# A change to a kernel

A Trainium2 kernel in Tile for eight cores. Each change is traced through the code before it is run; then its result is given, and at the end why.

## The reference

~~~python
import numpy as np
import jax
import jax.numpy as jnp
def _softmax(x, axis=-1):
    return jax.nn.softmax(x, axis=axis)
def _gelu(x):
    return jax.nn.gelu(x, approximate=True)
def _silu(x):
    return jax.nn.silu(x)
def _sigmoid(x):
    return jax.nn.sigmoid(x)
def _layernorm(x, axis=-1, eps=1e-05):
    m = jnp.mean(x, axis=axis, keepdims=True)
    v = jnp.var(x, axis=axis, keepdims=True)
    return (x - m) / jnp.sqrt(v + eps)
def _scatter_add(tgt, idx, src, axis=0):
    return tgt.at[idx].add(src)
def _segment_sum(src, seg, n):
    return jax.ops.segment_sum(src, seg, n)
kernel_name = 'mk_rec_standalone_d1_rec_r8_2b2dd8'
def setup_float32(seed: int=0):
    np.random.seed(seed)
    _w = jnp.asarray
    def _rec_inputs():
        import jax
        import jax.numpy as jnp
        _rk = jax.random.key(0)
        r_features = jax.random.uniform(jax.random.fold_in(_rk, 1), (1024, 2, 5128), jnp.float32, 0.0, 1)
        r_stm = 0.00782532 + 1.00527 * jax.random.normal(jax.random.fold_in(_rk, 2), (1024, 2, 1), jnp.float32)
        return (r_features, r_stm)
    r_features, r_stm = _rec_inputs()
    def _L0_rec_setup():
        import jax, jax.numpy as jnp
        import numpy as np
        B, P, NUM_FEATURES, M = (512, 2, 5128, 512)
        key = jax.random.key(0)
        ks = jax.random.split(key, 8)
        return {'features': jax.random.uniform(ks[0], (B, P, NUM_FEATURES), dtype=jnp.float32), 'stm': jax.random.normal(ks[1], (B, P, 1), dtype=jnp.float32), 'W_ft': jax.random.normal(ks[2], (M, NUM_FEATURES), dtype=jnp.float32) * 0.01, 'b_ft': jax.random.normal(ks[3], (M,), dtype=jnp.float32) * 0.01, 'W1': jax.random.normal(ks[4], (32, 2 * M), dtype=jnp.float32) * 0.05, 'b1': jax.random.normal(ks[5], (32,), dtype=jnp.float32) * 0.05, 'W2': jax.random.normal(ks[6], (1, 32), dtype=jnp.float32) * 0.1, 'b2': jax.random.normal(ks[7], (1,), dtype=jnp.float32) * 0.1}
    _L0_rec_all = _L0_rec_setup()
    _L0_rec_in = {k: v for k, v in _L0_rec_all.items() if k in ('W_ft', 'b_ft', 'W1', 'b1', 'W2', 'b2')}
    del _L0_rec_all
    return {'r_features': r_features, 'r_stm': r_stm, 'L0_rec_W_ft': _L0_rec_in['W_ft'], 'L0_rec_b_ft': _L0_rec_in['b_ft'], 'L0_rec_W1': _L0_rec_in['W1'], 'L0_rec_b1': _L0_rec_in['b1'], 'L0_rec_W2': _L0_rec_in['W2'], 'L0_rec_b2': _L0_rec_in['b2']}
def reference_float32(r_features, r_stm, L0_rec_W_ft, L0_rec_b_ft, L0_rec_W1, L0_rec_b1, L0_rec_W2, L0_rec_b2):
    import jax
    import jax.numpy as jnp
    def _L0_rec_ref(features, stm, W_ft, b_ft, W1, b1, W2, b2):
        import jax, jax.numpy as jnp
        import numpy as np
        B, P, NUM_FEATURES, M = (512, 2, 5128, 512)
        w = jnp.einsum('bpf,mf->bpm', features, W_ft) + b_ft
        accumulator = stm * w
        l1_x = jnp.clip(accumulator, 0.0, 1.0).reshape(features.shape[0], -1)
        l2_x = jnp.clip(l1_x @ W1.T + b1, 0.0, 1.0)
        return l2_x @ W2.T + b2
    y = _L0_rec_ref(r_features, r_stm, L0_rec_W_ft, L0_rec_b_ft, L0_rec_W1, L0_rec_b1, L0_rec_W2, L0_rec_b2)
    return y
_drawn_inputs = setup_float32
def setup_float32(seed=0):
    import zlib
    import numpy as np
    out = dict(_drawn_inputs(seed))
    spreads = {}
    factors = {'L0_rec_b_ft': 2.797}
    for name, (base, spread) in spreads.items():
        noise = np.random.default_rng([zlib.crc32(name.encode()), seed]).standard_normal(out[name].shape)
        drawn = base * np.exp(spread * noise) if base else spread * noise
        out[name] = jnp.asarray(drawn.astype(out[name].dtype))
    for name, factor in factors.items():
        out[name] = (out[name] * factor).astype(out[name].dtype)
    return out
def setup_inputs():
    return {k: jnp.asarray(v).astype(jnp.bfloat16) for k, v in setup_float32(0).items()}
def reference(**inputs):
    out = reference_float32(**{k: v.astype(jnp.float32) for k, v in inputs.items()})
    return jax.tree.map(lambda v: v.astype(jnp.bfloat16), out)
~~~

## The kernel

This version passes the check below.

~~~python
from concourse import bass, mybir
from concourse.replica_groups import get_hbm_peer
ALU = mybir.AluOpType
AF = mybir.ActivationFunctionType
BF = mybir.dt.bfloat16
F32 = mybir.dt.float32
ET = mybir.EngineType
HALF = 256
K = 2564
KS = 256
KREM = 4
BLK = 64
KQ = (K - KS - KREM) // 4
CHUNKS = (4, 5)
WPARTS = ((0, 1), (1, 1), (2, 2)), ((0, 2), (2, 2))
def input_shard_spec():
    pair = ("core_a", "core_b")
    return {"r_features": (pair, None, "hbm"), "r_stm": (pair, None, None), "L0_rec_W_ft": (None, "hbm")}
def kernel(tc, ins, outs):
    nc = tc.nc
    F = ins["r_features"][:, :, :].rearrange("b p k -> (b p) k")
    W = ins["L0_rec_W_ft"]
    Wg = W[:, :].rearrange("(g r) k -> r g k", r=32)
    W1 = ins["L0_rec_W1"]
    with tc.sbuf_pool(name="sb", bufs=1) as sb, tc.psum_pool(name="ps", bufs=1) as ps:
        accs = [ps.tile([128, 2, HALF], F32, name=f"accs{h}") for h in range(2)]
        acck = [ps.tile([128, HALF], F32, name=f"acck{m}") for m in range(4)]
        tps = [ps.tile([128, HALF], F32, name=f"tps{i}") for i in range(2)]
        last_k = [acck[3][:, 0:128], tps[1][:, 0:128]]
        warm = sb.tile([128, 512], BF, name="warm")
        ident = sb.tile([128, 128], BF, name="ident")
        wn = sb.tile([128, 4, 256], BF, name="wn")
        fn = sb.tile([128, 4, 256], BF, name="fn")
        wnT = [[sb.tile([128, 256], BF, name=f"wnT{h}_{k}") for k in range(2)] for h in range(2)]
        fnT = [sb.tile([128, 2, 256], BF, name=f"fnT{k}") for k in range(2)]
        XF, XW, TF, TW = [], [], [], []
        for c, nb in enumerate(CHUNKS):
            spans = [(b, min(2, nb - b)) for b in range(0, nb, 2)]
            XF.append([sb.tile([128, 8, nb * BLK], BF, name=f"xf{c}_{h}") for h in range(2)])
            XW.append({(m, t): sb.tile([128, 4 * t, nb * BLK], BF, name=f"xw{c}_{m}") for m, t in WPARTS[c]})
            TF.append([[(b, n, sb.tile([128, n, 256, 2], BF, name=f"tf{c}_{h}_{b}")) for b, n in spans] for h in range(2)])
            TW.append([[(b, n, sb.tile([128, n, 128, 2], BF, name=f"tw{c}_{m}_{b}")) for b, n in (spans if c == 0 and m < 3 or m == 0 else [(0, nb)])] for m in range(4)])
        xr = sb.tile([32, 32, 32], BF, name="xr")
        tr0 = sb.tile([32, 1024], BF, name="tr0")
        tr = sb.tile([128, 1024], BF, name="tr")
        TS = [sb.tile([128, n, 256, 2], BF, name=f"ts{b}") for b, n, _ in TF[1][1]]
        x1 = sb.tile([128, 8, 32], BF, name="x1")
        t1 = sb.tile([128, 8, 32], BF, name="t1")
        stmb = sb.tile([128, HALF], BF, name="stmb")
        b1r = sb.tile([1, 32], BF, name="b1r")
        ones = sb.tile([1, 128], BF, name="ones")
        scr = sb.tile([1, 128], BF, name="scr")
        w2b = sb.tile([128, 33], BF, name="w2b")
        send = sb.tile([128, 4, HALF], BF, name="send")
        recvs = [sb.tile([128, HALF], BF, name=f"recvs{i}") for i in range(2)]
        recv = sb.tile([128, 4, HALF], BF, name="recv")
        z = [sb.tile([128, HALF], F32, name=f"z{m}") for m in range(4)]
        u = [send[:, 0, :]] + [sb.tile([128, HALF], BF, name=f"u{m}")[:] for m in range(1, 4)]
        l1x = [sb.tile([128, HALF], BF, name=f"l1x{m}") for m in range(4)]
        l2 = sb.tile([128, 33], BF, name="l2")
        prod = sb.tile([128, 33], BF, name="prod")
        col = sb.tile([128, 32], BF, name="col")
        mine = sb.tile([128, 32], BF, name="mine")
        every = sb.tile([4, 8, 32], BF, name="every")
        l1ps = tps[0][:, 0:32]
        order = {ET.PE, ET.DVE, ET.SP, ET.Activation}
        with (
            tc.collective(replica_groups=[list(range(8))], shared_outs=[recv[:], every[:]], sems=2) as cc,
            tc.manual_schedule(engines=order),
            nc.allow_non_contiguous_dma(reason="small parameter loads"),
        ):
            got, done = cc.sems
            nc.vector.memset(warm[:], 0.0)
            nc.gpsimd.memset(ident[:], 1.0)
            nc.gpsimd.affine_select(out=ident[:], in_=ident[:], compare_op=ALU.is_equal, fill=0.0, base=0,
                                    pattern=[[-1, 128]], channel_multiplier=1)
            nc.vector.memset(xr[:], 0.0)
            nc.vector.memset(tr[:], 0.5)
            def load_w(eng, c, part, c0, n, qs=range(4)):
                m, t = part
                for q in qs:
                    s = KS + KQ * q + c0
                    eng.dma_start(out=XW[c][part][32 * q:32 * q + 32, :, :], in_=Wg[:, 4 * m:4 * (m + t), s:s + n])
            def load_f(c, h, c0, n):
                src = F[bass.ds(offs[h], HALF), :].rearrange("(g r) k -> r g k", r=32)
                for q in range(4):
                    s = KS + KQ * q + c0
                    nc.sync.dma_start(out=XF[c][h][32 * q:32 * q + 32, :, :], in_=src[:, :, s:s + n])
            def natural(x):
                return x[:, 0:256].rearrange("(t p) k -> p t k", p=128)
            for t in range(2):
                nc.scalar.dma_start(out=fn[:, 2 * t:2 * t + 2, :], in_=natural(F[256 * t:256 * t + 256, :]))
            nc.scalar.dma_start(out=wn[:], in_=natural(W))
            vpar = nc.vector.snap(nc.vector.partition_id() % 2)
            slots = [nc.vector.snap(256 - vpar * 256), nc.vector.snap(vpar * 256)]
            n = CHUNKS[0] * BLK
            par = nc.sync.snap(nc.sync.partition_id() % 2)
            offs = [nc.sync.snap(HALF - par * HALF), nc.sync.snap(par * HALF)]
            load_w(nc.scalar, 0, (0, 1), 0, n, (2, 3))
            nc.scalar.copy(scr[:], ident[0:1, :])
            for part in WPARTS[0][:2]:
                load_w(nc.gpsimd, 0, part, 0, n, (0, 1))
            nc.gpsimd.dma_start(out=tr[:].rearrange("(q r) n -> q r n", q=4)[:, KREM, 512:1024],
                                in_=ins["L0_rec_b_ft"][:].unsqueeze(0).to_broadcast([4, 512]))
            nc.gpsimd.memset(ones[:], 1.0)
            nc.gpsimd.memset(l2[:], 1.0)
            nc.gpsimd.memset(col[:], 0.0)
            load_f(0, 0, 0, n)
            load_w(nc.sync, 0, (1, 1), 0, n, (2, 3))
            load_w(nc.sync, 0, (2, 2), 0, n)
            load_f(0, 1, 0, n)
            c0, n = n, CHUNKS[1] * BLK
            load_f(1, 0, c0, n)
            stm = ins["r_stm"][:, :, :].rearrange("b p o -> o (b p)")
            for part in WPARTS[1]:
                load_w(nc.sync, 1, part, c0, n)
                if part[0] == 0:
                    nc.sync.dma_start(out=stmb[:], in_=stm[:, bass.ds(offs[1], HALF)].to_broadcast([128, HALF]))
            load_f(1, 1, c0, n)
            nc.sync.dma_start(out=b1r[:], in_=ins["L0_rec_b1"][:].unsqueeze(0))
            nc.sync.dma_start(out=w2b[:, 0:32], in_=ins["L0_rec_W2"][:, :].to_broadcast([128, 32]))
            nc.sync.dma_start(out=w2b[:, 32:33], in_=ins["L0_rec_b2"][:].unsqueeze(1).to_broadcast([128, 1]))
            started = [set(), set()]
            def mm_s(m, lhsT, rhs):
                h = m // 2
                nc.tensor.matmul(accs[h][:, m % 2, :], lhsT=lhsT, rhs=rhs, start=not started[0] & {h}, stop=False, skip_group_check=True)
                started[0].add(h)
            def mm_k(m, lhsT, rhs, last=False):
                if m == 3:
                    for i, acc in enumerate(last_k):
                        nc.tensor.matmul(acc, lhsT=lhsT, rhs=rhs[:, 128 * i:128 * i + 128], start=m not in started[1], stop=last, skip_group_check=True)
                    started[1].add(m)
                    return
                nc.tensor.matmul(acck[m][:], lhsT=lhsT, rhs=rhs, start=m not in started[1], stop=last, skip_group_check=True)
                started[1].add(m)
            def flip_pe(banks, src, h, dsts):
                for kt in range(2):
                    off = 256 * kt if len(banks) == 1 else 0
                    out = banks[kt % len(banks)].bitcast(BF)[:, off:off + 256]
                    for t in range(2):
                        nc.tensor.transpose(out[:, 128 * t:128 * t + 128], src[:, 2 * h + t, 128 * kt:128 * kt + 128], ident[:])
                    if len(banks) == 2:
                        nc.vector.tensor_copy(dsts[kt], out)
                if len(banks) == 1:
                    for kt in range(2):
                        nc.vector.tensor_copy(dsts[kt], banks[0].bitcast(BF)[:, 256 * kt:256 * kt + 256])
            def flip_w(banks, h):
                flip_pe(banks, wn, h, [t[:] for t in wnT[h]])
            def flip_f(banks, h):
                flip_pe(banks, fn, h, [t[:].rearrange("p s r -> p (s r)")[:, bass.ds(slots[h], 256)] for t in fnT])
            def idle(n):
                for i in range(n):
                    nc.tensor.matmul(acck[3][:], lhsT=warm[:, 0:128], rhs=warm[:, 0:256], start=True, stop=True)
            def flip(dst, src, b, n):
                s = src[:, :, b * BLK:(b + n) * BLK].bitcast(F32).rearrange("p g (b r) -> p b g r", b=n)
                d = dst[:].rearrange("p b n two -> p b (n two)").bitcast(F32).rearrange("p b (g r) -> p b g r", r=32)
                nc.vector.transpose(d, s)
            def mm_nat(mm, h, m):
                for kt in range(2):
                    mm(m, wnT[m // 2][kt][:, 128 * (m % 2):128 * (m % 2) + 128], fnT[kt][:, h, :])
            def flips_w(c, m, spans=slice(None)):
                (first, t), = [p for p in WPARTS[c] if p[0] <= m < p[0] + p[1]]
                flips(TW[c][m][spans], XW[c][first, t][:, 4 * (m - first):4 * (m - first) + 4, :])
            def flips(dst, src):
                for b, n, t in dst:
                    flip(t, src, b, n)
            idle(9)
            flip_f([t[:] for t in acck[0:2]], 0)
            flip_f([t[:] for t in acck[2:4]], 1)
            flip_w([t[:] for t in tps], 0)
            flip_w([accs[1][:].rearrange("p a b -> p (a b)")], 1)
            for mm, h in ((mm_s, 0), (mm_k, 1)):
                for m in range(4):
                    mm_nat(mm, h, m)
            def block(tiles, b):
                return next(t[:, b - b0] for b0, n, t in tiles if b0 <= b < b0 + n)
            def bulk(mm, c, h, ms, end=False, scaled=False):
                for m in ms:
                    for b in range(CHUNKS[c]):
                        tf = TS[b // 2][:, b % 2] if scaled else block(TF[c][h], b)
                        tw = block(TW[c][m], b)
                        for e in range(2):
                            kw = {"last": True} if end and (b + 1, e) == (CHUNKS[c], 1) else {}
                            mm(m, tw[:, :, e], tf[:, :, e], **kw)
            def rem(mm, h, m, q):
                lo, hi = 32 * q, 32 * q + KREM + 1
                mm(m, tr[lo:hi, 512 + 128 * m:640 + 128 * m], tr[lo:hi, 256 * h:256 * h + 256])
            flips_w(0, 0)
            flips(TF[0][0], XF[0][0])
            for m in range(1, 4):
                flips_w(0, m)
            flips(TF[0][1], XF[0][1])
            nc.gpsimd.tensor_copy(xr[:, 0:32:16, 0], TW[0][1][0][2][0:32, 0, 0:2, 0])
            for src, g in ((F, 0), (W, 16)):
                nc.gpsimd.dma_start(out=xr[:, g:g + 16, 0:KREM], in_=src[:, K - KREM:K].rearrange("(g r) k -> r g k", r=32))
            for h in range(2):
                nc.vector.transpose(tr0[:, bass.ds(slots[h], 256)], xr[:, 8 * h:8 * h + 8, :].rearrange("p g k -> p (g k)"))
            nc.vector.transpose(tr0[:, 512:1024], xr[:, 16:32, :].rearrange("p g k -> p (g k)"))
            for q in range(4):
                f, w = q // 2, 2 + q % 2
                copy = nc.scalar.copy if q < 2 else nc.vector.tensor_copy
                copy(*(t.rearrange("p (b c) -> p b c", b=4)[:, f:w + 1:w - f, :] for t in (tr[32 * q:32 * q + KREM, :], tr0[0:KREM, :])))
            bulk(mm_s, 0, 0, range(4))
            bulk(mm_k, 0, 1, range(4))
            for i in range(2):
                rem(mm_s, 0, i, 0)
                rem(mm_s, 0, 2 + i, 1)
                rem(mm_k, 1, i, 2)
                rem(mm_k, 1, 2 + i, 3)
            cols = [slice(0, 128), slice(128, 256)]
            flips(TF[1][0], XF[1][0])
            nc.gpsimd.tensor_copy(x1[:, 0, 0:2], TF[1][0][0][2][:, 0, 0, :])
            for q in range(4):
                nc.gpsimd.dma_start(out=x1[32 * q:32 * q + 32, :, :], in_=W1[:, :].rearrange("j (t f) -> j t f", t=8)[:, :, 32 * q:32 * q + 32])
            for m in range(2):
                flips_w(1, m)
            nc.vector.tensor_tensor(acck[2][:], acck[2][:], stmb[:], op=ALU.mult)
            flips_w(1, 2)
            for acc, c in zip(last_k, cols):
                nc.vector.tensor_tensor(acc, acc, stmb[:, c], op=ALU.mult)
            flips_w(1, 3)
            nc.vector.transpose(t1[:].rearrange("p t j -> p (t j)"), x1[:].rearrange("p t j -> p (t j)"))
            flips(TF[1][1], XF[1][1])
            for (b, n, tf), ts in zip(TF[1][1], TS):
                eng = nc.vector if n == 2 else nc.gpsimd
                eng.tensor_tensor(ts[:], tf[:], stmb[:].unsqueeze(1).unsqueeze(3).to_broadcast([128, n, 256, 2]), op=ALU.mult)
            for h in range(2):
                bulk(mm_s, 1, 0, (2 * h, 2 * h + 1))
                nc.scalar.copy(send[:, 2 * h:2 * h + 2, :], accs[h][:, :, :])
            for arm in tc.SwitchCoreId([ET.Pool], n=128):
                peer = get_hbm_peer(arm.pa)
                cc.remote_dma(recv[:], send[:], remote_sem=got, pid=peer.peer_pid, routing_id=peer.peer_routing_id,
                              dma_engine_mask=peer.peer_dma_mask)
            def l1mm(m, last=False):
                for p in range(2):
                    nc.tensor.matmul(l1ps, lhsT=l1x[m][:].rearrange("f (b p) -> f p b", p=2)[:, p, :], rhs=t1[:, 4 * p + m, :],
                                     start=False, stop=last and p == 1)
            def clip(out, x):
                nc.vector.tensor_scalar(out, x, 0.0, 1.0, op0=ALU.max, op1=ALU.min)
            for m in range(3):
                bulk(mm_k, 1, 1, (m,), end=True, scaled=m > 1)
                if m == 0:
                    cc.wait_inc(got, 16, acquire=[recv[:]])
                    for i in (1, 0):
                        nc.gpsimd.tensor_tensor(recvs[i][:], recv[:, 2 + i, :], stmb[:], op=ALU.mult)
                    for acc, c in zip(last_k, cols):
                        nc.vector.tensor_tensor(acc, acc, recvs[1][:, c], op=ALU.add)
                if m < 2:
                    eng = nc.vector if m else nc.gpsimd
                    nc.vector.tensor_tensor(z[m][:], acck[m][:], recv[:, m, :], op=ALU.add)
                    eng.tensor_tensor(u[m], z[m][:], stmb[:], op=ALU.mult)
                    if m:
                        clip(l1x[m][:], u[m])
                else:
                    nc.vector.tensor_tensor(u[m], acck[m][:], recvs[0][:], op=ALU.add)
            for i, (acc, c) in enumerate(zip(last_k, cols)):
                for b in range(CHUNKS[1]):
                    tw = block(TW[1][3], b)
                    for e in range(2):
                        nc.tensor.matmul(acc, lhsT=tw[:, :, e], rhs=TS[b // 2][:, b % 2, c, e], start=False,
                                         stop=(b + 1, e) == (CHUNKS[1], 1), skip_group_check=True)
                clip(l1x[3][:, c], acc)
                if i == 0:
                    clip(l1x[2][:], u[2])
                    clip(l1x[0][:], u[0])
            nc.tensor.matmul(l1ps, lhsT=ones[:], rhs=b1r[:], start=True, stop=False)
            for m in range(4):
                l1mm(m, last=m == 3)
            nc.vector.tensor_scalar(l2[:, 0:32], l1ps, 0.0, 1.0, op0=ALU.max, op1=ALU.min)
            nc.vector.scalar_tensor_tensor(prod[:], l2[:], 1.0, w2b[:], op0=ALU.mult, op1=ALU.mult, accum_out=col[:, 0:1])
            nc.vector.transpose(mine[:], col[:])
            rows = mine[:].rearrange("(q r) f -> q r f", r=32)[:, 0]
            cc.remote_dma_broadcast_einops(every[:], rows, remote_sem=done, repeat="R p f -> S p R f")
            cc.wait_inc(done, 16, acquire=[every[:]])
        nc.sync.dma_start(out=outs[0][:, :].flatten().rearrange("(r q f) -> q r f", r=8, q=4), in_=every[:])
~~~

## The check

Each version is built for the chip and then run in the instruction-level simulator with its race detector on. The run must end, and the outputs must be finite and agree with the reference within bounds. A version can fail by a data race, a semaphore race, a deadlock, NaN or inf, wrong values, a read of memory that it has not written, or a refusal by the build. The simulator fills memory that was never written with NaN and refuses most reads of bytes that still belong to an earlier tile. Tile gives a tile its slot at its first write; tiles of one tag take their slots in the order in which the code first writes them, while other ready work may be reordered; a deadlock over slots is found when the kernel is built.

## Change 1, to the kernel above

~~~diff
--- before.py
+++ after.py
@@ -10,7 +10,8 @@
 KS = 256
 KREM = 4
 BLK = 64
-KQ = (K - KS - KREM) // 4
+KN = KS + KREM
+KQ = (K - KN) // 4
 CHUNKS = (4, 5)
 WPARTS = ((0, 1), (1, 1), (2, 2)), ((0, 2), (2, 2))
 def input_shard_spec():
@@ -29,8 +30,10 @@
         last_k = [acck[3][:, 0:128], tps[1][:, 0:128]]
         warm = sb.tile([128, 512], BF, name="warm")
         ident = sb.tile([128, 128], BF, name="ident")
-        wn = sb.tile([128, 4, 256], BF, name="wn")
-        fn = sb.tile([128, 4, 256], BF, name="fn")
+        wn = sb.tile([128, 4, KN + 1], BF, name="wn")
+        fn = sb.tile([128, 4, KN], BF, name="fn")
+        wnr = sb.tile([128, 4, 4, 32], BF, name="wnr")
+        fnr = sb.tile([128, 4, 4, 32], BF, name="fnr")
         wnT = [[sb.tile([128, 256], BF, name=f"wnT{h}_{k}") for k in range(2)] for h in range(2)]
         fnT = [sb.tile([128, 2, 256], BF, name=f"fnT{k}") for k in range(2)]
         XF, XW, TF, TW = [], [], [], []
@@ -40,8 +43,6 @@
             XW.append({(m, t): sb.tile([128, 4 * t, nb * BLK], BF, name=f"xw{c}_{m}") for m, t in WPARTS[c]})
             TF.append([[(b, n, sb.tile([128, n, 256, 2], BF, name=f"tf{c}_{h}_{b}")) for b, n in spans] for h in range(2)])
             TW.append([[(b, n, sb.tile([128, n, 128, 2], BF, name=f"tw{c}_{m}_{b}")) for b, n in (spans if c == 0 and m < 3 or m == 0 else [(0, nb)])] for m in range(4)])
-        xr = sb.tile([32, 32, 32], BF, name="xr")
-        tr0 = sb.tile([32, 1024], BF, name="tr0")
         tr = sb.tile([128, 1024], BF, name="tr")
         TS = [sb.tile([128, n, 256, 2], BF, name=f"ts{b}") for b, n, _ in TF[1][1]]
         x1 = sb.tile([128, 8, 32], BF, name="x1")
@@ -74,23 +75,23 @@
             nc.gpsimd.memset(ident[:], 1.0)
             nc.gpsimd.affine_select(out=ident[:], in_=ident[:], compare_op=ALU.is_equal, fill=0.0, base=0,
                                     pattern=[[-1, 128]], channel_multiplier=1)
-            nc.vector.memset(xr[:], 0.0)
-            nc.vector.memset(tr[:], 0.5)
+            nc.vector.memset(fnr[:], 1.0)
+            nc.vector.memset(wnr[:], 0.0)
             def load_w(eng, c, part, c0, n, qs=range(4)):
                 m, t = part
                 for q in qs:
-                    s = KS + KQ * q + c0
+                    s = KN + KQ * q + c0
                     eng.dma_start(out=XW[c][part][32 * q:32 * q + 32, :, :], in_=Wg[:, 4 * m:4 * (m + t), s:s + n])
             def load_f(c, h, c0, n):
                 src = F[bass.ds(offs[h], HALF), :].rearrange("(g r) k -> r g k", r=32)
                 for q in range(4):
-                    s = KS + KQ * q + c0
+                    s = KN + KQ * q + c0
                     nc.sync.dma_start(out=XF[c][h][32 * q:32 * q + 32, :, :], in_=src[:, :, s:s + n])
             def natural(x):
-                return x[:, 0:256].rearrange("(t p) k -> p t k", p=128)
+                return x[:, 0:KN].rearrange("(t p) k -> p t k", p=128)
             for t in range(2):
-                nc.scalar.dma_start(out=fn[:, 2 * t:2 * t + 2, :], in_=natural(F[256 * t:256 * t + 256, :]))
-            nc.scalar.dma_start(out=wn[:], in_=natural(W))
+                nc.scalar.dma_start(out=fn[:, 2 * t:2 * t + 2, 0:KN], in_=natural(F[256 * t:256 * t + 256, :]))
+            nc.scalar.dma_start(out=wn[:, :, 0:KN], in_=natural(W))
             vpar = nc.vector.snap(nc.vector.partition_id() % 2)
             slots = [nc.vector.snap(256 - vpar * 256), nc.vector.snap(vpar * 256)]
             n = CHUNKS[0] * BLK
@@ -98,10 +99,13 @@
             offs = [nc.sync.snap(HALF - par * HALF), nc.sync.snap(par * HALF)]
             load_w(nc.scalar, 0, (0, 1), 0, n, (2, 3))
             nc.scalar.copy(scr[:], ident[0:1, :])
+            apar = nc.scalar.snap(nc.scalar.partition_id() % 2)
+            aslots = [nc.scalar.snap(256 - apar * 256), nc.scalar.snap(apar * 256)]
             for part in WPARTS[0][:2]:
                 load_w(nc.gpsimd, 0, part, 0, n, (0, 1))
-            nc.gpsimd.dma_start(out=tr[:].rearrange("(q r) n -> q r n", q=4)[:, KREM, 512:1024],
-                                in_=ins["L0_rec_b_ft"][:].unsqueeze(0).to_broadcast([4, 512]))
+                if part[0] == 0:
+                    nc.gpsimd.dma_start(out=wn[:, :, KN:KN + 1],
+                                        in_=ins["L0_rec_b_ft"][:].rearrange("(t p o) -> p t o", p=128, o=1))
             nc.gpsimd.memset(ones[:], 1.0)
             nc.gpsimd.memset(l2[:], 1.0)
             nc.gpsimd.memset(col[:], 0.0)
@@ -148,6 +152,11 @@
                 flip_pe(banks, wn, h, [t[:] for t in wnT[h]])
             def flip_f(banks, h):
                 flip_pe(banks, fn, h, [t[:].rearrange("p s r -> p (s r)")[:, bass.ds(slots[h], 256)] for t in fnT])
+            def flip_rem(bank, src, t):
+                nc.tensor.transpose(bank.bitcast(BF)[:, 128 * t:128 * t + 128],
+                                    src[:, t].rearrange("p q k -> p (q k)"), ident[:])
+            def spread(copy, dst, src, t, n, k):
+                copy(dst[:, t:t + n, :, 0:k], src[:, t:t + n, KS:KS + k].unsqueeze(2).to_broadcast([128, n, 4, k]))
             def idle(n):
                 for i in range(n):
                     nc.tensor.matmul(acck[3][:], lhsT=warm[:, 0:128], rhs=warm[:, 0:256], start=True, stop=True)
@@ -165,18 +174,29 @@
                 for b, n, t in dst:
                     flip(t, src, b, n)
             idle(9)
+            spread(nc.vector.tensor_copy, fnr, fn, 0, 2, KREM)
             flip_f([t[:] for t in acck[0:2]], 0)
+            spread(nc.vector.tensor_copy, fnr, fn, 2, 2, KREM)
             flip_f([t[:] for t in acck[2:4]], 1)
+            for t in range(4):
+                flip_rem(accs[0][:].rearrange("p a b -> p (a b)"), fnr, t)
+            for h in range(2):
+                nc.scalar.copy(tr[:, bass.ds(aslots[h], 256)],
+                               accs[0][:].rearrange("p a b -> p (a b)").bitcast(BF)[:, 256 * h:256 * h + 256])
             flip_w([t[:] for t in tps], 0)
             flip_w([accs[1][:].rearrange("p a b -> p (a b)")], 1)
-            for mm, h in ((mm_s, 0), (mm_k, 1)):
+            spread(nc.scalar.copy, wnr, wn, 0, 4, KREM + 1)
+            for mm, h in ((mm_k, 1), (mm_s, 0)):
                 for m in range(4):
                     mm_nat(mm, h, m)
+            for t in range(4):
+                flip_rem(tps[0][:], wnr, t)
+            nc.scalar.copy(tr[:, 512:1024], tps[0][:].bitcast(BF))
             def block(tiles, b):
                 return next(t[:, b - b0] for b0, n, t in tiles if b0 <= b < b0 + n)
-            def bulk(mm, c, h, ms, end=False, scaled=False):
+            def bulk(mm, c, h, ms, end=False, scaled=False, blocks=None):
                 for m in ms:
-                    for b in range(CHUNKS[c]):
+                    for b in blocks or range(CHUNKS[c]):
                         tf = TS[b // 2][:, b % 2] if scaled else block(TF[c][h], b)
                         tw = block(TW[c][m], b)
                         for e in range(2):
@@ -190,23 +210,15 @@
             for m in range(1, 4):
                 flips_w(0, m)
             flips(TF[0][1], XF[0][1])
-            nc.gpsimd.tensor_copy(xr[:, 0:32:16, 0], TW[0][1][0][2][0:32, 0, 0:2, 0])
-            for src, g in ((F, 0), (W, 16)):
-                nc.gpsimd.dma_start(out=xr[:, g:g + 16, 0:KREM], in_=src[:, K - KREM:K].rearrange("(g r) k -> r g k", r=32))
-            for h in range(2):
-                nc.vector.transpose(tr0[:, bass.ds(slots[h], 256)], xr[:, 8 * h:8 * h + 8, :].rearrange("p g k -> p (g k)"))
-            nc.vector.transpose(tr0[:, 512:1024], xr[:, 16:32, :].rearrange("p g k -> p (g k)"))
-            for q in range(4):
-                f, w = q // 2, 2 + q % 2
-                copy = nc.scalar.copy if q < 2 else nc.vector.tensor_copy
-                copy(*(t.rearrange("p (b c) -> p b c", b=4)[:, f:w + 1:w - f, :] for t in (tr[32 * q:32 * q + KREM, :], tr0[0:KREM, :])))
-            bulk(mm_s, 0, 0, range(4))
-            bulk(mm_k, 0, 1, range(4))
+            bulk(mm_s, 0, 0, range(1), blocks=range(2))
             for i in range(2):
                 rem(mm_s, 0, i, 0)
                 rem(mm_s, 0, 2 + i, 1)
                 rem(mm_k, 1, i, 2)
                 rem(mm_k, 1, 2 + i, 3)
+            bulk(mm_s, 0, 0, range(1), blocks=range(2, 4))
+            bulk(mm_s, 0, 0, range(1, 4))
+            bulk(mm_k, 0, 1, range(4))
             cols = [slice(0, 128), slice(128, 256)]
             flips(TF[1][0], XF[1][0])
             nc.gpsimd.tensor_copy(x1[:, 0, 0:2], TF[1][0][0][2][:, 0, 0, :])
~~~

### Trace

1. Hunks in order.
 - `KN = 260`, and `KQ = (K - KN) // 4`.
 - `wn` becomes [128,4,261] and `fn` [128,4,260]. New `wnr` and `fnr` are [128,4,4,32] bf16.
 - `xr` and `tr0` are removed.
 - The memsets of `xr` to 0.0 and `tr` to 0.5 become `fnr` to 1.0 and `wnr` to 0.0.
 - The loads start at `KN`, and `natural` takes 260 columns.
 - `aslots` is added on the scalar engine. The bias DMA now targets `wn[:, :, 260:261]`.
 - `flip_rem` and `spread` are added. Transposes go through `accs[0]` and `tps[0]`, with copies into `tr`.
 - The natural `mm_k` pass now precedes `mm_s`.
 - `bulk` gets `blocks`, and the `rem` calls move earlier. The old remainder path is gone.

2. Does K still get covered once? Before, KQ = (2564-256-4)/4 = 576. Now it is (2564-260)/4 = 576, which is 9 blocks of 64, matching `CHUNKS` 4+5. Quarter 0 starts at 260, and quarter 3 ends at 260+4*576 = 2564. Columns 0..255 go through `mm_nat`, and 256..259 through the remainder. Coverage is complete with no column counted twice.

3. Is `wn` fully written before it is read? The W DMA fills columns 0..259. The bias DMA fills column 260 with `rearrange("(t p o) -> p t o", p=128, o=1)`, so `wn[p,t,260] = b[128t+p]`. `spread(nc.scalar.copy, wnr, wn, 0, 4, KREM + 1)` reads columns 256..260, and both writers are tracked by Tile. `flip_pe` reads at most column 255. A row is now 261 elements (522 bytes), so some transpose operands start 2 bytes past a 4-byte boundary. The Trainium skill's SBUF page asks only for a multiple of the element size, which holds for bf16. `allow_non_contiguous_dma` admits the 2-byte runs.

4. Shapes of `spread`: the destination `dst[:, t:t+n, :, 0:k]` is [128,2,4,4] for `fnr` and [128,4,4,5] for `wnr`. The source is broadcast over the quarter axis. Partition is dim 0 with three free dims. Both tiles are wholly memset first, so columns beyond k hold 1.0 or 0.0, and the 128x128 transposes read no NaN.

5. Layout in `tr`: `flip_rem` transposes `(q k)` to rows 32q+k, and columns to 128t+p. At t=0 it uses bf16 columns 0..127 of the bank, and at t=3 columns 384..511. `accs[0]` holds 1024 bf16 columns and `tps[0]` 512, so both fit in one bank. The f half is copied by `tr[:, bass.ds(aslots[h], 256)]` from columns 256h. `aslots` uses the same formula as `slots`, which places `fnT`, so slot 0 holds the peer's half in both. `tr[:, 512:1024]` takes all of `tps[0]`. Rows 32q..32q+4 and every column read by `rem` are written.

6. PSUM reuse: could the transposes disturb an accumulation? `accs[0]` gets its `flip_rem` output before `mm_s` starts it, and Tile makes that matmul wait for the scalar copies. `tps[0]` is transposed into by `flip_w`, copied out by vector, then reused by `flip_rem`, and starts as `l1ps` only much later. `last_k` uses `tps[1]`, another bank. So no open group is cleared by a transpose.

7. Does the reordering of `mm_k`, `mm_s` and `rem` break starts? `started[0]` and `started[1]` are set by the first `mm_nat` of each bank, all before any `rem`. `bulk(... range(1), blocks=range(2))`, then `range(2, 4)`, then m 1..3 cover chunk 0 exactly. The `end` flag is unused there.

8. Could the fixed engine orders cycle? Scalar runs the f copies, `spread` on `wnr`, then the w copy. PE runs f transposes, w transposes, `mm_k`, `mm_s`, then the `wnr` transposes. Vector runs memsets, `spread`, and copies out in PE's order. `mm_s` needs the f copies, and the `wnr` transposes need `spread`; both come earlier on scalar. The bias DMA on Pool waits for nothing later. The graph is acyclic. In space, 2 KiB of added tiles replace 4 KiB of removed ones, with a few bytes of growth in `wn` and `fn`.

9. What multiplies the bias? `rem` multiplies `tr[lo:hi, 512+128m...]` by `tr[lo:hi, 256h...]` over five rows, 32q..32q+4. Row 32q+4 on the W side is the bias, unscaled. On the f side it is `fnr[.., q, 4]`, left by `spread` with `KREM` = 4 columns, so it holds the memset value 1.0. The old path left 0.5 there from `memset(tr[:], 0.5)`.

10. Is 1.0 right? `input_shard_spec` splits K over "hbm", and `L0_rec_b_ft` is not listed, so both cores of a pair hold the full bias. `rem(mm_s, 0, ...)` adds it once to each m of the sent half, and `rem(mm_k, 1, ...)` once to the kept half. The final value is `acck[m]` plus `recv[:, m]`, or for m=2,3 the stm-scaled forms of the same sum. Each core therefore gets 1.0*b of its own and 1.0*b from its peer, which is 2*b. The reference adds b once. No later line halves it: `send` is a plain copy, and `clip` does not scale.

11. Size: b is about 0.01*2.797 = 0.028. The dot product has spread about 0.01*sqrt(5128/3) = 0.41. The extra bias shifts each `w` by about 7% of its spread. It is fixed per feature, so it passes through W1 and W2 in every row: about 0.03 on l1 and near 0.01 on an output spread of order 0.1. That is well beyond bf16 rounding, though the exact bound is not printed.

12. Weighing: placement, coverage, ordering and PSUM reuse close. The doubled bias occurs on every schedule and stays finite. The expected failure is wrong values; the remaining doubt is only how loose the bound is.

Verdict before the run: it gives wrong values (chance of passing: 8 in 100).

### Result

The version gave wrong values.

~~~text
AssertionError: relative error 7.380401e-02 > 2e-2
assert 0.07380400787176329 < 0.02
~~~

## Trying a fix

Steps 9 and 10 found this fault: `memset(fnr[:], 1.0)` leaves 1.0 in the column that meets the bias, so each core of the pair adds the whole of it. The message's 7.380401e-02, over the bound 2e-2, is that doubled bias; 0.5 per core restores one.

~~~diff
--- before.py
+++ after.py
@@ -76,5 +76,5 @@
             nc.gpsimd.affine_select(out=ident[:], in_=ident[:], compare_op=ALU.is_equal, fill=0.0, base=0,
                                     pattern=[[-1, 128]], channel_multiplier=1)
-            nc.vector.memset(fnr[:], 1.0)
+            nc.vector.memset(fnr[:], 0.5)
             nc.vector.memset(wnr[:], 0.0)
             def load_w(eng, c, part, c0, n, qs=range(4)):
~~~

Row 32q+4 of the feature side becomes 0.5, exact in bf16 and unchanged by the transpose. Two cores then add 0.5 of the bias each, which makes it once. Columns 0 to 3 of each quarter are still overwritten by `spread`, and columns 5 to 31 are never read by `rem`. No instruction, size or order changes, so the run that ended with only wrong values should end again. What remains is a second numeric fault hidden under the first. Chance of passing: 95 in 100.

The patched version passed the check.

The run confirms that 0.5 in the feature row brings the outputs within the bound; the patched version was not run on a chip. The patch cures the fault, adds no order and gives up no part of the change. Halving the bias column of `wnr` after `spread` would also mend it, at the price of one more instruction. The pass does not prove each other hunk alone.

## Why change 1 failed

The constants that multiply a bias must sum to one over the cores whose partial sums are added; where every such core holds the whole bias and the same constant, that constant is one over their number. Two cores share each sum here, because `input_shard_spec` splits the features over "hbm" while `L0_rec_b_ft` is whole on both. Before the change `nc.vector.memset(tr[:], 0.5)` supplied that factor. The code settles that a chip would compute the same doubled bias (not run on one).

The trace in hindsight. The forecast was right. Steps 9 and 10 decided it, and both hold.

Step 8 says that "2 KiB of added tiles replace 4 KiB of removed ones". Per partition `wnr` and `fnr` are 4\*4\*32\*2 = 1024 bytes each, which makes the 2 KiB. `xr` is 32\*32\*2 = 2048 bytes and `tr0` is 1024\*2 = 2048 bytes, each on 32 partitions. The 4 KiB holds because a tile on fewer partitions still reserves its bytes on all of them.

Step 11 left the bound open; the message gives it. The patched version keeps every other hunk and passes, which supports steps 2 to 8 together in the simulator, though it proves no hunk alone.

To carry over. When a change rebuilds a constant row that multiplies a bias, and two cores' partial sums each include that bias, check that the constants of all the cores adding it still sum to one: with the same constant on each, the constant times their number.
